# A change to a kernel

A Trainium2 kernel in raw Bass. Each change is traced through the code before it is run; then its result is given, and at the end why.

## The inputs

The reference program's inputs, by name, type and shape:

~~~text
L0_attn_x: float32 [16, 256, 128]
L0_attn_w: float32 [384, 128]
L0_attn_w_out: float32 [128, 128]
L0_ffn_Wqkv: float32 [6, 128, 3072]
L0_ffn_q_scale: float32 [6, 64]
L0_ffn_k_scale: float32 [6, 64]
L0_ffn_Wo: float32 [6, 1024, 128]
L0_ffn_ln_g: float32 [6, 128]
L0_ffn_ln_b: float32 [6, 128]
L0_ffn_W1: float32 [6, 128, 682]
L0_ffn_b1: float32 [6, 682]
L0_ffn_W2: float32 [6, 341, 128]
L0_ffn_b2: float32 [6, 128]
~~~

## The kernel

This version passes the check below. Parts that the changes do not touch are left out, as marked.

~~~python
from contextlib import ExitStack
import numpy as np
import concourse.bass as bass
from concourse import mybir
from concourse.alu_op_type import AluOpType as ALU
F32 = mybir.dt.float32
F32R = mybir.dt.float32r
BF16 = mybir.dt.bfloat16
I32 = mybir.dt.int32
ACT = mybir.ActivationFunctionType
AX = mybir.AxisListType
P = 128
NB, T, D = 16, 256, 128
NT = T // P
DEPTH, HEADS, DH, WIN = 6, 16, 64, 32
INNER = HEADS * DH
FF = int(D * 4 * 2 / 3)
FFB = [(0, 128), (128, 128), (256, FF - 256)]
LH = 8
EPS_LN, EPS_L2SQ, EPS_K = 1e-5, 1e-24, 1e-6
RSQRT_SEED = float(0x5F3759DF)
NEWTON = 3
CUBIC = 0.375
RSQ_STEPS = 10
ROPE_RING = 3
AHEAD = 3
V_DMAS = 10
GRP = 2 * T
ORDER = {
    "pe": """
        proj.0 proj.1 tr.2' pt.3'' w1.1''' tr.3' ot.1'' pv.3'' proj.2 proj.3 tr.4' w1.2''' ot.2'' tr.5'
# ... lines 32 to 43 stand in the diff
        norm.6' add.0 add.1 add.2 norm.7' add.3 add.4 norm.0 add.5 norm.1 norm.2 add.6 norm.3 norm.4 add.7
        norm.5 """,
}
def order(engine):
    for word in ORDER[engine].split():
        kind, i = word.rstrip("'").split(".")
        yield kind, int(i), word.count("'")
def fills(*kinds):
    return [(k, i) for lag in range(4) for k, i, g in order("pe") if g == lag and k in kinds]
PROJ_ORDER = fills("proj", "v")
TRB_ORDER = fills("pt", "ot")
class Count:
    def __init__(self, sem, per):
        self.sem, self.per = sem, per
    def at(self, batch, n):
        return batch * self.per + n
def build(nc, x_in, w_in, w_out_in, Wqkv, q_scale, k_scale, Wo, ln_g, ln_b, W1, b1, W2, b2,
          rotary, masks, ident_in, pick_in, gather_in, seg_in, out):
    ctx = ExitStack()
    with ctx:
# ... lines 64 to 67 left out
        def sem(name):
            return ctx.enter_context(nc.semaphore(name))
# ... lines 70 to 73 left out
        X = sb("X", [P, NB * T])
        wqkv_raw = sb("wqkv_raw", [P, 3 * INNER])
# ... lines 76 to 79 left out
        qks_raw = sb("qks_raw", [P, 2, DH])
        wqkv_hi = sb("wqkv_hi", [P, 3 * INNER], F32R)
        wqkv_lo = sb("wqkv_lo", [P, 3 * INNER], F32R)
        wo = sb("wo", [P, 8, D])
        w1 = sb("w1", [P, 2 * FF])
        w2 = sb("w2", [P, 3, D])
        vec = sb("vec", [P, 9])
        rot = sb("rot", [P, NT, 4, DH])
        rots = sb("rots", [P, NT, 4, DH])
# ... lines 89 to 100 left out
        ss = sb("ss", [P, 64 + NT])
        rsq_i = sb("rsq_i", [P, 64 + NT], I32)
        rsq_s = sb("rsq_s", [P, 64 + NT])
        rinv = sb("rinv", [P, 64 + NT])
        qT = sb("qT", [P, 8, T])
        kT = sb("kT", [P, 8, WIN + T])
        V = sb("V", [P, 4, 2, 4, 2, DH + 1])
        Vt = sb("Vt", [P, NT, 2, 4, 2, DH + 1])
# ... lines 109 to 127 left out
        rsq_x = b_c[:, 0:64 + NT]
        rsq_t = b_c[:, 128:128 + 64 + NT]
        rsq_y = b_c[:, 256:256 + 64 + NT]
        qTf = qT[:].rearrange("p a b -> p (a b)")
        kTf = kT[:].rearrange("p a b -> p (a b)")
        Vf = V[:].rearrange("p a b c d e -> p (a b c d e)")
        pick = wo[:]
        gather = ropes[:, 0:2, :].rearrange("p a b -> p (a b)").rearrange("p (m n) -> p m n", m=LH)
        la_w = gel[:].rearrange("p a b -> p (a b)").rearrange("p (m n) -> p m n", m=4)
        OTf = OT[:].rearrange("p a b -> p (a b)")
        la_x, la_q, la_kn, la_y = (qTf[:, i * 512:(i + 1) * 512] for i in range(4))
        la_k = [kTf[:, i * 512:(i + 1) * 512] for i in range(2)]
        la_v = [OTf[:, i * 512:(i + 1) * 512] for i in range(2)]
        la_qn = [OTf[:, 1024:1536], OTf[:, 1536:2048]]
        la_seg = kTf[:, 1024:1536]
        la_w_rows = w2[:]
        X1 = qn[:].rearrange("p a b -> p (a b)").rearrange("p (t c) -> p t c", c=D)
        ln_tmp = Vf[:, 0:NB * NT * D].rearrange("p (t c) -> p t c", c=D)
        ln_sq = [b[:, 0:2, :].rearrange("p a b -> p (a b)").rearrange("p (t c) -> p t c", c=D) for b in (sq, ropec)]
# ... lines 147 to 152 stand in the diff
        ln_step = sem("ln_step")
        ln_sqd = sem("ln_sqd")
        ln_tr = sem("ln_tr")
        ln_cp = sem("ln_cp")
        la_wt = sem("la_wt")
        la_wc = sem("la_wc")
        la_step = per_batch("la_step", 9)
        la_pe = per_batch("la_pe", 4)
        la_act = per_batch("la_act", 3)
        la_yc = per_batch("la_yc", 1)
        la_po = per_batch("la_po", 1)
        la_xin = per_batch("la_xin", 16)
        la_vb = per_batch("la_vb", 8)
        la_kv = per_batch("la_kv", 8)
        la_sc = per_batch("la_sc", 8)
# ... lines 168 to 177 left out
        w_hi = sem("w_hi")
        w_lo = sem("w_lo")
# ... lines 180 to 186 left out
        proj_full = per_batch("proj_full", 12)
        squared = per_batch("squared", 8)
        roped = per_batch("roped", 8)
# ... lines 190 to 215 left out
        c_xn = per_batch("c_xn", 1)
        c_gelu = per_batch("c_gelu", 3)
        c_h = per_batch("c_h", 3)
        c_x2 = per_batch("c_x2", 1)
        out_rows = out.rearrange("b (t p) c -> p (b t) c", p=P)
        vb_bank = [bank[2], bank[4], bank[5]]
        block = ctx.enter_context(nc.Block())
        LA_STEPS = NB * T // GRP
        def la_pipeline(eng, head, channels):
            for piece in head(1, 1):
                piece()
            channels(1, 1, head(2, 0), False)
            channels(2, 0, head(3, 1), True)
            with eng.Fori(1, LA_STEPS // 2 - 1) as j:
                channels(2 * j + 1, 1, head(2 * j + 2, 0), True)
# ... lines 231 to 246 stand in the diff
            for g in range(3, NB):
                body(last + g + 1, g, (0, 1, 2, 3), None, {2: DEPTH - 1, 3: DEPTH - 1})
            body(last + NB + 1, 0, (1, 2, 3), None, {2: DEPTH - 1, 3: DEPTH - 1}, end=1)
            body(last + NB + 2, 1, (2, 3), None, {2: DEPTH - 1, 3: DEPTH - 1}, end=2)
            body(last + NB + 3, 2, (3,), None, {3: DEPTH - 1})
        def is_first(layer):
# ... lines 253 to 266 stand in the diff
                        step(n - lag, conv_c[1], i)
                    continue
                if kind == "rsqrt":
                    if 0 in lags or 2 in lags:
                        step(n, 0 in lags, 2 in lags)
                elif lag in lags:
                    if kind in ("proj", "v"):
                        step(n - lag, i, layer)
                    elif kind == "ln":
                        step(n - lag, n, c_layers[lag])
                    elif kind in ("wo", "w1", "w2"):
# ... lines 278 to 283 stand in the diff
        def chunk(c):
            return (c // 2) % 2, c % 2, c // 4
        def heads8(ap):
            return ap.rearrange("p (h d) -> p h d", h=8)
        def halves(ap):
            return ap.rearrange("p (h a d) -> p h a d", h=8, a=2)
        def table(t, i):
# ... lines 291 to 296 stand in the diff
                eng.sem_inc(held, 1)
        def bank_free(eng, a, n):
            kind, i = PROJ_ORDER[n - 2]
            batch = a if n >= 2 else a - 1
            if kind == "proj":
                eng.wait_ge(roped.sem, roped.at(batch, i + 1))
            else:
# ... lines 304 to 309 stand in the diff
                sp.sem_inc(s.sem, s.per)
            sp.sem_inc(start, 1)
            for k in range(4):
                rows = slice(8 * k, 8 * k + 8)
                sp.dma_start(X1[:, rows, :], x_in.rearrange("b (t p) c -> p (b t) c", p=P)[:, rows, :]).then_inc(x_in_sem[k], 16)
            sp.dma_start(ident[:], ident_in).then_inc(const_in, 16)
            sp.dma_start(la_w_rows, w_in.rearrange("(m p) c -> p m c", p=P)).then_inc(la_const_in, 16)
            sp.dma_start(la_w[:, 3, :], w_out_in).then_inc(la_const_in, 16)
            sp.dma_start(pick, pick_in).then_inc(la_const_in, 16)
            sp.dma_start(gather, gather_in).then_inc(la_const_in, 16)
            sp.dma_start(la_seg, seg_in).then_inc(la_const_in, 16)
            sp.dma_start(rot[:], rotary).then_inc(const_in, 16)
            sp.dma_start(mask_f[:], masks).then_inc(const_in, 16)
            def load_weights(layer):
                def col(name, i, src, n=P):
                    sp.dma_start(vec_raw[0:n, i:i + 1], src).then_inc(w_in_sem, 16)
                one = slice(layer, layer + 1) if isinstance(layer, int) else bass.ds(layer, 1)
                sp.dma_start(wqkv_raw[:], Wqkv[one].rearrange("l p n -> p (l n)")).then_inc(w_in_sem, 16)
# ... lines 328 to 340 left out
                sp.dma_start(qks_raw[:, 0, :], q_scale[one].broadcast_to([P, DH])).then_inc(w_in_sem, 16)
                sp.dma_start(qks_raw[:, 1, :], k_scale[one].broadcast_to([P, DH])).then_inc(w_in_sem, 16)
            load_weights(0)
            sp.wait_ge(ln_cp, 8)
            with sp.Fori(0, NB * T // GRP) as i:
                sp.wait_ge(la_pe.sem, la_pe.at(i, 3))
                sp.dma_start(la_x, X[:, bass.ds(i * GRP, GRP)]).then_inc(la_xin.sem, 16)
            sp.wait_ge(la_out.sem, la_out.at(NB * T // GRP, 1))
# ... lines 349 to 353 left out
                sp.dma_start(xraw[0:64, :], X[0:64, place(g)]).then_inc(x_loaded.sem, 16)
                sp.dma_start(xraw[64:P, 1:T], X[64:P, bass.ds(g * T, T - 1)]).then_inc(x_loaded.sem, 16)
            def place_v(n):
                sp.wait_ge(v_copied.sem, v_copied.at(n, 4))
                sp.wait_ge(o_full.sem, o_full.at(n - 1, 4))
                for mo in range(2):
                    half = 64 * mo
                    def move(dst, pair, odd, src, tiles, rows):
                        d = V[dst:dst + rows].rearrange("p (t w) o j r c -> p t w o (j r c)", w=2)[:, tiles, pair, odd]
                        v = Vt[src:src + rows].rearrange("p t m j r c -> p t m (j r c)")
                        v = v[:, 0:1, mo] if tiles == slice(1, 2) and src == P - WIN else v[:, tiles, mo]
                        sp.dma_start(d, v).then_inc(v_placed.sem, 16)
                    both = slice(0, 2)
                    move(half, 0, 1, 0, both, 64)
                    move(half, 1, 1, 64, both, 64)
# ... lines 369 to 375 stand in the diff
                        sp.wait_ge(c_x1.sem, c_x1.at(n - 2, 1))
                    sp.dma_start(xres[:], X[:, place(wrap(g - 1))]).then_inc(xres_loaded.sem, 16)
                if has_a:
                    sp.wait_ge(xs_lo_done.sem, xs_lo_done.at(n, 1))
                    load_x(wrap(g + 1))
                if has_d:
                    sp.wait_ge(c_x2.sem, c_x2.at(n - 3, 1))
                    sp.dma_start(X[:, place(wrap(g - 3))], x2[:]).then_inc(x_stored.sem, 16)
                if has_a:
                    place_v(n)
                if end == 1:
                    sp.wait_ge(x_loaded.sem, x_loaded.at(DEPTH * NB + 1, 32))
                    sp.wait_ge(trA_full.sem, trA_full.at(DEPTH * NB, 8))
                    sp.wait_ge(x1_saved, 16)
                    sp.dma_start(X1, out_rows).then_inc(x1_back, 16)
                if end == 2:
                    for k in range(7):
                        store_out(k)
            def store_out(k):
                sp.wait_ge(fin_add, k + 1)
                rows = slice(4 * k, 4 * k + 4)
                sp.dma_start(out_rows[:, rows, :], X1[:, rows, :]).then_inc(fin_dma, 16)
            def wrap(g):
                if isinstance(g, int):
                    return g % NB
                return (g + NB) % NB
            def loads(layer):
                hold(sp, sp_held, w_lo, 3 * layer)
# ... lines 404 to 406 left out
            pipeline(sp, body, loads=loads)
            sp.wait_ge(x_stored.sem, x_stored.at(DEPTH * NB, 16))
# ... lines 409 to 411 left out
        def _(pe):
            pe.wait_ge(start, 1)
            pe.wait_ge(const_in, 3 * 16)
            def rows_to_X(first, norm_steps):
                for k in range(8):
                    pe.wait_ge(ln_step, first + norm_steps[k // 2])
                    if first or k >= 2:
                        pe.wait_ge(ln_cp, (8 if first else 0) + k - 1 if not (first and k < 2) else 8)
# ... lines 420 to 479 left out
            pe.matmul(b_sim[:], identb[:], maskb[:, 0, :].unsqueeze(1).broadcast_to([P, 8, 2 * WIN]),
                      start=True, stop=True).then_inc(sim_begun, 1)
            def a_proj(a, c, layer):
                kind, hh, t = chunk(c)
                n = PROJ_ORDER.index(("proj", c))
                if layer is not None and c in (0, 2):
                    pe.wait_ge(w_lo, 3 * layer + c // 2 + 1)
# ... lines 487 to 489 left out
                cols = slice(kind * INNER + hh * 512, kind * INNER + hh * 512 + 512)
                rows = slice(t * P, t * P + P)
                o = b_proj[n % 2][:]
                pe.matmul(o, xs_hi[:, rows], wqkv_hi[:, cols], start=True, stop=False)
                pe.matmul(o, xs_hi[:, rows], wqkv_lo[:, cols], start=False, stop=False)
                pe.matmul(o, xs_lo[:, rows], wqkv_hi[:, cols], start=False, stop=True).then_inc(proj_full.sem, 1)
            def a_v(a, i, layer):
                t, mo = i // 2, i % 2
                n = PROJ_ORDER.index(("v", i))
                if layer is not None and i == 0:
                    pe.wait_ge(w_lo, 3 * layer + 3)
                bank_free(pe, a, n)
                rows = slice(t * P, t * P + P)
# ... lines 503 to 505 left out
                pe.matmul(o, xs_hi[:, rows], wv(wqkv_hi), start=True, stop=False)
                pe.matmul(o, xs_hi[:, rows], wv(wqkv_lo), start=False, stop=False)
                pe.matmul(o, xs_lo[:, rows], wv(wqkv_hi), start=False, stop=True).then_inc(proj_full.sem, 1)
# ... lines 509 to 528 left out
            def b_pt(b, u):
                pe.wait_ge(p_ready.sem, p_ready.at(b, u + 1))
                trB_free(b, "pt", u)
# ... lines 532 to 534 left out
            def trB_free(b, kind, u):
                at = TRB_ORDER.index((kind, u))
                k, n = TRB_ORDER[at - 1]
                batch = b if at else b - 1
                if k == "pt":
# ... lines 540 to 542 left out
            def b_pv(b, u):
# ... lines 544 to 548 left out
                for j in range(4):
                    for w in range(4):
                        for slot in range(2):
                            rows = slice(64 * slot, 64 * slot + 64)
# ... lines 553 to 558 left out
            def b_ot(b, u):
                pe.wait_ge(on_done.sem, on_done.at(b, u + 1))
                trB_free(b, "ot", u)
# ... lines 562 to 575 left out
            def c_var_(c, _):
                pe.wait_ge(c_d.sem, c_d.at(c, 1))
                pe.wait_ge(c_dsq.sem, c_dsq.at(c, 1))
                for t in range(NT):
                    mm = pe.matmul(b_c[:, t:t + 1], dsq[:, t * P:(t + 1) * P], mean_w[:, 0:1], start=True, stop=True)
                mm.then_inc(c_full.sem, 1)
            def c_ln_(c, n, layer):
                pe.wait_ge(rsq_step.sem, rsq_step.at(n, RSQ_STEPS))
                for t in range(NT):
                    mm = pe.matmul(b_c[:, t * P:(t + 1) * P], rinv[:, 64 + t:65 + t].broadcast_to([P, P]), ident[:],
                                   start=True, stop=True)
                mm.then_inc(c_full.sem, 1)
            def c_w1(c, j, layer):
# ... lines 589 to 594 left out
                for part in range(2):
                    cols = slice(part * FF + f0, part * FF + f0 + n)
                    mm = pe.matmul(b_c[0:n, part * T:(part + 1) * T], w1[:, cols], xn[:], start=True, stop=True)
# ... lines 598 to 604 left out
            steps = {"proj": a_proj, "v": a_v, "tr": a_tr, "qk": b_qk,
                     "pt": b_pt, "pv": b_pv, "ot": b_ot, "wo": c_wo,
                     "mean": c_mean, "var": c_var_, "ln": c_ln_, "w1": c_w1, "w2": c_w2}
            def fin_tr_(k):
                pe.wait_ge(x_stored.sem, x_stored.at((DEPTH - 1) * NB + 2 * k + 2, 16))
                if k >= 2:
                    pe.wait_ge(fin_add, k - 1)
                else:
                    pe.wait_ge(roped.sem, roped.at(DEPTH * NB, 8))
                    pe.wait_ge(v_copied.sem, v_copied.at(DEPTH * NB, 4))
                for t in range(4):
                    i = 4 * k + t
                    mm = pe.transpose(b_proj[k % 2][:, t * P:(t + 1) * P], X[:, i * P:(i + 1) * P], ident[:])
                mm.then_inc(fin_tr, 1)
            steps["fin"] = fin_tr_
            pipeline(pe, lambda *z, **k: run_slots(steps, "pe", *z, **k))
            fin_tr_(7)
# ... lines 622 to 632 stand in the diff
                for k in range(4):
# ... lines 634 to 642 stand in the diff
            row_norm(0)
            act.wait_ge(la_wt, 1)
            act.activation(la_w[:, 0:3, :], b_sim[:, 0:3 * P].rearrange("p (m n) -> p m n", m=3), ACT.Copy).then_inc(la_wc, 1)
            def la_head(i, b):
                def exp_q():
                    act.wait_ge(la_step.sem, la_step.at(i, 2))
                    act.activation(la_q, la_q, ACT.Exp, scale=LH ** -0.5).then_inc(la_act.sem, 1)
                def exp_k():
                    act.wait_ge(la_pe.sem, la_pe.at(i, 2))
                    act.wait_ge(la_kv.sem, la_kv.at(i - 1, 1))
                    act.activation(la_k[b], bank[1][:], ACT.Exp, scale=LH ** -0.5).then_inc(la_act.sem, 1)
                def v():
                    act.wait_ge(la_pe.sem, la_pe.at(i, 3))
                    act.wait_ge(la_vb.sem, la_vb.at(i - 1, 1))
                    act.activation(la_v[b], bank[1][:], ACT.Copy).then_inc(la_act.sem, 1)
# ... lines 658 to 666 left out
            def a_xs(a, _):
                act.wait_ge(x_loaded.sem, x_loaded.at(a, 32))
                act.wait_ge(proj_full.sem, proj_full.at(a - 1, 12))
                act.activation(xs_hi[:], xraw[:], ACT.Copy).then_inc(xs_hi_done.sem, 1)
            def a_proj(a, c, layer):
                n = PROJ_ORDER.index(("proj", c))
                act.wait_ge(proj_full.sem, proj_full.at(a, n + 1))
                act.wait_ge(ss_done.sem, ss_done.at(a, c - 1) if c >= 2 else ss_done.at(a - 1, c + 7))
                act.activation(sq[:, c % 2, :], b_proj[n % 2][:], ACT.Square).then_inc(squared.sem, 1)
            def a_v(a, i, layer):
                n = PROJ_ORDER.index(("v", i))
                act.wait_ge(proj_full.sem, proj_full.at(a, n + 1))
                act.wait_ge(v_placed.sem, v_placed.at(a - 1, 16 * V_DMAS))
                act.activation(Vt[:, i // 2, i % 2, :, :, 0:DH], b_proj[n % 2][:].rearrange("p (i r c) -> p i r c", i=4, r=2),
                               ACT.Copy).then_inc(v_copied.sem, 1)
            def a_tr(a, c):
                kind, hh, t = chunk(c)
# ... lines 684 to 686 left out
                pad = WIN if kind else 0
                dst = (kT if kind else qT)[:, 4 * hh:4 * hh + 4, pad + t * P:pad + (t + 1) * P]
                act.activation(dst, b_trA[:].rearrange("p (j q) -> p j q", j=4), ACT.Copy).then_inc(trA_copied.sem, 1)
            act.wait_ge(sim_begun, 1)
            def b_mk(b, u):
                act.wait_ge(sim_shift.sem, sim_shift.at(b, u) if u else sim_shift.at(b - 1, 4))
                act.activation(heads8(b_sim[:]), mask_f[:, u // 2, :].unsqueeze(1).broadcast_to([P, 8, 2 * WIN]),
# ... lines 694 to 697 left out
            def b_pt(b, u):
                act.wait_ge(trB_full.sem, trB_full.at(b, TRB_ORDER.index(("pt", u)) + 1))
                act.wait_ge(o_full.sem, o_full.at(b, u - 1) if u >= 2 else o_full.at(b - 1, u + 3))
                act.activation(PT[:, u % 2, :], b_trB[:], ACT.Copy).then_inc(pt_copied.sem, 1)
            def b_ot(b, u):
                t, par = UNIT[u]
                act.wait_ge(trB_full.sem, trB_full.at(b, TRB_ORDER.index(("ot", u)) + 1))
# ... lines 705 to 727 left out
            steps = {"xs": a_xs, "proj": a_proj, "v": a_v, "tr": a_tr, "mk": b_mk, "qk": b_qk,
                     "pt": b_pt, "ot": b_ot, "x1": c_x1_, "mean": c_mean, "ln": c_ln_,
                     "w1": c_w1}
            def w_cs(c, layer, k):
# ... lines 732 to 734 left out
                    act.wait_ge(c_full.sem, c_full.at(c, 1))
                    act.activation(wo[:], wo_raw[:], ACT.Copy).then_inc(w_c, 1)
                elif k == 1:
                    act.wait_ge(c_xn.sem, c_xn.at(c, 1))
                    act.activation(vec[:, 0:2], vec_raw[:, 0:2], ACT.Copy).then_inc(w_c, 1)
                elif k == 2:
                    act.wait_ge(c_full.sem, c_full.at(c, 7))
                    act.activation(w1[:], w1_raw[:], ACT.Copy).then_inc(w_c, 1)
                else:
                    act.wait_ge(c_x2.sem, c_x2.at(c, 1))
                    act.activation(w2[:, 0:2, :], w2_raw[:, 0:2, :], ACT.Copy)
                    act.activation(w2[0:f2, 2, :], w2_raw[0:f2, 2, :], ACT.Copy)
                    act.activation(vec[:, 2:5], vec_raw[:, 2:5], ACT.Copy)
                    act.activation(vec[0:f2, 5:6], vec_raw[0:f2, 5:6], ACT.Copy)
                    act.activation(vec[:, 6:8], vec_raw[:, 6:8], ACT.Copy)
# ... lines 750 to 757 stand in the diff
            def la_channels(i, b, _, __):
                for m in range(LH):
                    pool.wait_ge(la_sc.sem, la_sc.at(i, m + 1))
                    pool.wait_ge(la_ym.sem, la_ym.at(i, m - 1) if m >= 2 else la_ym.at(i - 1, m + 7))
                    pool.tensor_tensor(Pr[:, m % 2, :], PT[:, m % 2, :], la_qn[b], ALU.mult).then_inc(la_z.sem, 1)
            la_pipeline(pool, lambda i, b: [], la_channels)
            def a_add(a, c):
                pool.wait_ge(roped.sem, roped.at(a, c + 1))
                pool.wait_ge(trA_full.sem, trA_full.at(a - 1, c + 1))
                pool.tensor_tensor(qn[:, c, :], ropec[:, c % ROPE_RING, :], ropes[:, c % ROPE_RING, :],
                                   ALU.add).then_inc(rope_sum.sem, 1)
            def a_norm(a, c):
                pool.wait_ge(rsq_step.sem, rsq_step.at(a, RSQ_STEPS))
                pool.wait_ge(rope_sum.sem, rope_sum.at(a, c + 1))
# ... lines 772 to 778 stand in the diff
        def _(dve):
            dve.wait_ge(start, 1)
            dve.memset(mean_w[:], 1.0 / D)
            dve.memset(xraw[64:P, 0:1], 0.0)
            dve.memset(Vt[:], 1.0)
            dve.memset(xsf[64:P, 0:1], 0.0).then_inc(setup, 1)
            n_ln = [0]
            def link(ins):
                n_ln[0] += 1
                ins.then_inc(ln_step, 1)
                dve.wait_ge(ln_step, n_ln[0])
            def rsqrt(step, wait, src, seed, tmp, dst):
                step(dve.tensor_scalar(seed, src.bitcast(I32), 1, None, ALU.logical_shift_right))
                wait()
                step(dve.tensor_scalar(dst.bitcast(I32), seed, -1.0, RSQRT_SEED, ALU.mult, ALU.add))
                for _ in range(NEWTON):
                    wait()
                    step(dve.scalar_tensor_tensor(tmp, dst, -0.5, dst, ALU.mult, ALU.mult))
                    wait()
                    step(dve.tensor_tensor(tmp, tmp, src, ALU.mult))
                    wait()
                    step(dve.scalar_tensor_tensor(dst, tmp, 1.5, dst, ALU.add, ALU.mult))
            def row_norm(first):
                n = NB * NT
                s, v, r = (st[:, j, 0:n] for j in range(3))
                def tiles(k):
                    return slice(8 * k, 8 * k + 8)
                def wide(a, k):
                    return a[:, tiles(k)].unsqueeze(2).broadcast_to([P, 8, D])
                def variance(k):
                    dve.wait_ge(ln_sqd, (4 if first else 0) + k + 1)
                    link(dve.tensor_reduce(v[:, tiles(k)], ln_sq[k % 2], AX.X, ALU.add))
                for k in range(4):
                    if not first:
                        dve.wait_ge(x_in_sem[k], 16)
                    elif k == 0:
                        dve.wait_ge(la_out.sem, la_out.at(NB * T // GRP, 1))
                    link(dve.tensor_reduce(s[:, tiles(k)], X1[:, tiles(k), :], AX.X, ALU.add))
                    link(dve.tensor_scalar(s[:, tiles(k)], s[:, tiles(k)], -1.0 / D, None, ALU.mult))
                    link(dve.tensor_tensor(ln_tmp[:, tiles(k), :], X1[:, tiles(k), :], wide(s, k), ALU.add))
                    if k:
                        variance(k - 1)
                variance(3)
                link(dve.tensor_scalar(v, v, 1.0 / D, EPS_LN, ALU.mult, ALU.add))
                rsqrt(link, lambda: None, v, rsq_i[:, 0:n], s, r)
                for k in range(4):
                    link(dve.tensor_tensor(ln_tmp[:, tiles(k), :], ln_tmp[:, tiles(k), :], wide(r, k), ALU.mult))
# ... lines 826 to 843 stand in the diff
            dve.wait_ge(const_in, 3 * 16)
# ... lines 845 to 852 stand in the diff
            def la_head(i, b):
                def own(n):
                    dve.wait_ge(la_step.sem, la_step.at(i, n))
                b3 = bank[0][:].rearrange("p (h l) -> p h l", l=LH)
                def q_max():
                    dve.wait_ge(la_pe.sem, la_pe.at(i, 1))
                    dve.tensor_reduce(m64, b3, AX.X, ALU.max).then_inc(la_step.sem, 1)
                def q_shift():
                    own(1)
                    dve.wait_ge(la_pe.sem, la_pe.at(i - 1, 4))
                    dve.tensor_tensor(q3, b3, m64.unsqueeze(2).broadcast_to([P, 64, LH]), ALU.subtract).then_inc(la_step.sem, 1)
                def q_sum():
                    dve.wait_ge(la_act.sem, la_act.at(i, 1))
                    dve.tensor_reduce(s64, q3, AX.X, ALU.add).then_inc(la_step.sem, 1)
                    own(3)
                    dve.reciprocal(s64, s64).then_inc(la_step.sem, 1)
                def q_scale():
                    own(4)
                    dve.tensor_tensor(q3, q3, s64.unsqueeze(2).broadcast_to([P, 64, LH]), ALU.mult).then_inc(la_step.sem, 1)
                def k_eps():
                    dve.wait_ge(la_act.sem, la_act.at(i, 2))
                    dve.tensor_scalar(la_k[b], la_k[b], EPS_K, None, ALU.add).then_inc(la_step.sem, 1)
                def k_sums():
                    own(6)
                    dve.tensor_tensor_scan(la_kn, la_seg, la_k[b], 0.0, ALU.mult, ALU.add).then_inc(la_step.sem, 1)
# ... lines 878 to 880 left out
                def q_over_k():
# ... lines 882 to 884 left out
                    dve.tensor_tensor(la_qn[b], bank[3][:], la_kn, ALU.mult).then_inc(la_step.sem, 1)
                return [q_max, q_shift, q_sum, q_scale, k_eps, k_sums, k_recip, q_over_k]
            def la_channels(i, b, head, has_out):
                def product(m):
                    dve.wait_ge(la_vb.sem, la_vb.at(i, m + 1))
                    dve.wait_ge(la_sc.sem, la_sc.at(i, m - 1) if m >= 2 else la_sc.at(i - 1, m + 7))
                    dve.tensor_tensor(On[:, m % 2, :], vb_bank[m % 3][:], la_k[b], ALU.mult).then_inc(la_kv.sem, 1)
                product(0)
                for m in range(LH):
# ... lines 894 to 897 left out
                    dve.tensor_tensor_scan(PT[:, m % 2, :], la_seg, On[:, m % 2, :], 0.0, ALU.mult, ALU.add).then_inc(la_sc.sem, 1)
# ... lines 899 to 902 left out
            def la_residual(i):
                dve.wait_ge(la_po.sem, la_po.at(i, 1))
                rows = X1[:, bass.ds((i - 1) * 4, 4), :]
                dve.tensor_tensor(rows, rows, obank[:, 1, :].rearrange("p (t c) -> p t c", c=D), ALU.add).then_inc(la_out.sem, 1)
            la_pipeline(dve, la_head, la_channels)
            la_residual(LA_STEPS)
            row_norm(1)
            dve.wait_ge(ln_tr, 16)
            dve.memset(kT[:, :, 0:WIN], 0.0)
            dve.memset(V[0:WIN, 0, 0], 0.0)
            dve.memset(V[64:64 + WIN, 0, 0], 0.0)
            dve.memset(ss[:], 1.0).then_inc(setup, 1)
            def a_xs(a, _):
                dve.wait_ge(xs_hi_done.sem, xs_hi_done.at(a, 1))
                dve.tensor_tensor(xs_lo[:], xraw[:], xs_hi[:].bitcast(F32), ALU.subtract).then_inc(xs_lo_done.sem, 1)
# ... lines 918 to 923 stand in the diff
                raw = halves(b_proj[n % 2][:])
                dve.tensor_tensor(halves(ropec[:, c % ROPE_RING, :]), raw, table(t, 2 * kind), ALU.mult)
                dve.tensor_tensor(halves(ropes[:, c % ROPE_RING, :]), raw[:, :, ::-1, :], table(t, 2 * kind + 1),
                                  ALU.mult).then_inc(roped.sem, 1)
            def sum_squares(a, c):
                dve.wait_ge(squared.sem, squared.at(a, c + 1))
                if c == 0:
                    dve.wait_ge(rsq_step.sem, rsq_step.at(a - 1, RSQ_STEPS))
                dve.tensor_reduce(ss[:, 8 * c:8 * c + 8], heads8(sq[:, c % 2, :]), AX.X, ALU.add).then_inc(ss_done.sem, 1)
            def rsqrt_(n, has_a, has_c):
                k = [0]
                def step(ins):
                    k[0] += 1
                    ins.then_inc(rsq_step.sem, 1)
                def wait():
# ... lines 939 to 947 left out
                step(dve.tensor_scalar(rsq_x, ss[:], EPS_L2SQ, None, ALU.max))
                wait()
                step(dve.tensor_scalar(rinv[:].bitcast(I32), rsq_x.bitcast(I32), -0.5, RSQRT_SEED, ALU.mult, ALU.add))
                wait()
                step(dve.tensor_tensor(rsq_t, rsq_x, rinv[:], ALU.mult))
                wait()
                step(dve.tensor_tensor(rsq_s[:], rsq_t, rinv[:], ALU.mult))
                step(dve.tensor_tensor(rsq_y, rsq_t, rinv[:], ALU.mult))
                wait()
                step(dve.scalar_tensor_tensor(rsq_t, rsq_y, 10.0 / 3.0, rsq_s[:], ALU.subtract, ALU.mult))
                wait()
                step(dve.scalar_tensor_tensor(rinv[:], rsq_t, 5.0, rinv[:], ALU.add, ALU.mult))
                wait()
                step(dve.scalar_tensor_tensor(rsq_t, rsq_x, -0.5 * CUBIC ** 3, rinv[:], ALU.mult, ALU.mult))
                wait()
                step(dve.tensor_tensor(rsq_t, rsq_t, rinv[:], ALU.mult))
                wait()
                step(dve.scalar_tensor_tensor(rinv[:], rsq_t, 1.5 * CUBIC, rinv[:], ALU.add, ALU.mult))
                assert k[0] == RSQ_STEPS
            def b_qk(b, u):
# ... lines 968 to 971 left out
                dve.wait_ge(trB_full.sem, trB_full.at(b, TRB_ORDER.index(("pt", u - 2)) + 1) if u >= 2
                            else trB_full.at(b - 1, TRB_ORDER.index(("pt", u + 2)) + 1))
                dve.tensor_tensor(heads8(Pr[:, u % 2, :]), s3, mx[:, u % 2, :].unsqueeze(2).broadcast_to([P, 8, 2 * WIN]),
                                  ALU.subtract).then_inc(sim_shift.sem, 1)
            def b_pv(b, u):
                dve.wait_ge(o_full.sem, o_full.at(b, u + 1))
                o4 = obank[:, :, 0:4 * 65].rearrange("p s (j c) -> p s j c", j=4)
                dve.reciprocal(rs[:], o4[:, :, :, DH]).then_inc(rs_done.sem, 1)
                dve.wait_ge(rs_done.sem, rs_done.at(b, u + 1))
                dve.wait_ge(trB_full.sem, trB_full.at(b, TRB_ORDER.index(("ot", u - 2)) + 1) if u >= 2
                            else trB_full.at(b - 1, TRB_ORDER.index(("ot", u + 2)) + 1))
                dve.tensor_tensor(On[:, u % 2, :].rearrange("p (j s c) -> p s j c", j=4, s=2), o4[:, :, :, 0:DH],
                                  rs[:].unsqueeze(3).broadcast_to([P, 2, 4, DH]), ALU.mult).then_inc(on_done.sem, 1)
            def c_x1_(c, _):
# ... lines 986 to 988 left out
                dve.tensor_tensor(x1[:], b_c[:, 0:T], xres[:], ALU.add).then_inc(c_x1.sem, 1)
            def c_mean(c, _):
                dve.wait_ge(c_full.sem, c_full.at(c, 2))
                dve.tensor_tensor(dlt[:], xsf[:], b_c[:, 0:T], ALU.subtract).then_inc(c_d.sem, 1)
            def c_var_(c, _):
                dve.wait_ge(c_full.sem, c_full.at(c, 3))
                dve.wait_ge(rsq_step.sem, rsq_step.at(c + 1, RSQ_STEPS))
                dve.tensor_scalar(ss[:, 64:64 + NT], b_c[:, 0:NT], EPS_LN, None, ALU.add).then_inc(c_var.sem, 1)
            def c_ln_(c, n, layer):
                dve.wait_ge(c_full.sem, c_full.at(c, 4))
                dve.wait_ge(c_xn.sem, c_xn.at(c - 1, 1))
                dve.tensor_tensor(lnt[:], dlt[:], b_c[:, 0:T], ALU.mult).then_inc(c_ln.sem, 1)
            def c_w1(c, j, layer):
                f0, n = FFB[j]
                dve.wait_ge(c_gelu.sem, c_gelu.at(c, j + 1))
                dve.scalar_tensor_tensor(hm[0:n, j, :], b_c[0:n, 0:T], vec[0:n, 3 + j:4 + j], gel[0:n, j % 2, :],
                                         ALU.add, ALU.mult).then_inc(c_h.sem, 1)
            def c_w2(c, _, layer):
                dve.wait_ge(c_full.sem, c_full.at(c, 8))
                dve.wait_ge(x_stored.sem, x_stored.at(c - 1, 16))
                dve.scalar_tensor_tensor(x2[:], b_c[:, 0:T], vec[:, 2:3], x1[:], ALU.add, ALU.add).then_inc(c_x2.sem, 1)
# ... lines 1010 to 1016 stand in the diff
                dve.wait_ge(fin_tr, k + 1)
# ... lines 1018 to 1024 stand in the diff
LN_ALL = LN_DONE[3]
def shape_constants():
    f = np.float32
    half = np.arange(0, DH, 2, dtype=f)
    inv_freq = (f(1.0) / f(10000.0) ** (half / f(DH))).astype(f)
    t = np.arange(T, dtype=f)
    freqs = (t[:, None] * inv_freq[None, :]).astype(f)
    freqs = np.concatenate([freqs, freqs], -1).astype(np.float64)
    base = ((half + f(0.4 * DH)) / f(1.4 * DH)).astype(f)
    power = ((t - T // 2) / f(WIN // 2)).astype(f)
    scale = base[None, :].astype(np.float64) ** power[:, None].astype(np.float64)
    scale = np.concatenate([scale, scale], -1)
    sign = np.where(np.arange(DH) < DH // 2, -1.0, 1.0)[None, :]
    cos, sin = np.cos(freqs), np.sin(freqs) * sign
    tab = np.stack([cos * scale, sin * scale, cos / scale, sin / scale], 1)
    rotary = tab.reshape(NT, P, 4, DH).transpose(1, 0, 2, 3).astype(f)
# ... lines 1041 to 1057 left out
def kernel(**inputs):
# ... lines 1059 to 1062 left out
    for name, a in [(n, inputs[n]) for n in _INS] + list(shape_constants().items()):
        a = np.ascontiguousarray(a)
        arrays[name] = a
        args.append(nc.dram_tensor(name, a.shape, mybir.dt.from_np(a.dtype), kind="ExternalInput").ap())
    args.append(nc.dram_tensor("out", (NB, T, D), F32, kind="ExternalOutput").ap())
# ... lines 1068 to 1070 left out
~~~

## The check

Each version is built for the chip and then run in the instruction-level simulator with its race detector on. The run must end, and the outputs must be finite and agree with the reference within bounds. A version can fail by a data race, a semaphore race, a deadlock, NaN or inf, wrong values, a read of memory that it has not written, or a refusal by the build. The simulator fills memory that was never written with NaN and refuses most reads of bytes that still belong to an earlier tile.

## Change 1, to the kernel above

~~~diff
--- before.py
+++ after.py
@@ -32,12 +32,12 @@
         proj.4 ot.3'' tr.6' w2.0''' tr.7' proj.5 proj.6 qk.0' wo.0'' qk.1' proj.7 v.0 mean.0'' pt.0' qk.2'
         v.1 v.2 var.0'' pt.1' pv.0' qk.3' v.3 ln.0'' pt.2' tr.0 pv.1' w1.0'' ot.0' tr.1 pv.2' """,
     "act": """
-        xs.0 wa.1 wa.2 tr.0' qk.3'' w1.0''' tr.1' ot.0'' proj.0 proj.1 tr.2' pt.3'' w1.1''' ot.1'' tr.3'
+        xs.0 tr.0' qk.3'' w1.0''' tr.1' ot.0'' proj.0 proj.1 tr.2' pt.3'' w1.1''' ot.1'' tr.3'
         mk.0' proj.2 tr.4' proj.3 w1.2''' wc.2''' ot.2'' tr.5' proj.4 tr.6' ot.3'' tr.7' proj.5 proj.6 mk.1'
         qk.0' x1.0'' wc.0'' proj.7 mk.2' v.0 mean.0'' qk.1' pt.0' v.1 mk.3' qk.2' v.2 pt.1' v.3 ln.0''
         wc.1'' pt.2' wc.3''' """,
     "dve": """
-        xs.0 wa.1 wa.2 pv.2'' w1.0''' sums.0 sums.1 proj.0 proj.1 w1.1''' pv.3'' proj.2 w1.2''' sums.2
+        xs.0 pv.2'' w1.0''' sums.0 sums.1 proj.0 proj.1 w1.1''' pv.3'' proj.2 w1.2''' sums.2
         sums.3 proj.3 proj.4 w2.0''' sums.4 proj.5 qk.0' proj.6 sums.5 sums.6 x1.0'' qk.1' proj.7 mean.0''
         sums.7 qk.2' var.0'' rsqrt.0 pv.0' ln.0'' qk.3' pv.1' """,
     "pool": """
@@ -147,6 +147,7 @@
         st = sb("st", [P, 4, 64])
         start = sem("start")
         const_in = sem("const_in")
+        rots_done = sem("rots_done")
         sim_begun = sem("sim_begun")
         x_in_sem = [sem(f"x_in_{k}") for k in range(4)]
         setup = sem("setup")
@@ -231,16 +232,16 @@
                 channels(2 * j + 2, 0, head(2 * j + 3, 1), True)
             channels(LA_STEPS - 1, 1, head(LA_STEPS, 0), True)
             channels(LA_STEPS, 0, [], True)
-        def pipeline(eng, body, conv_a=None, loads=None):
+        def pipeline(eng, body, loads=None):
             body(1, 0, (0,), 0, None)
             body(2, 1, (0, 1), None, None)
             body(3, 2, (0, 1, 2), None, {2: 0})
             for l in range(DEPTH - 1):
                 loads and loads(l + 1)
                 for g in range(3, NB):
-                    body(l * NB + g + 1, g, (0, 1, 2, 3), None, {2: l, 3: l})
-                conv_a and conv_a(l + 1)
-                body(l * NB + NB + 1, 0, (0, 1, 2, 3), l + 1, {2: l, 3: l})
+                    body(l * NB + g + 1, g, (0, 1, 2, 3), None, {2: l, 3: l},
+                         edge=("last", l + 1) if g == NB - 1 else None)
+                body(l * NB + NB + 1, 0, (0, 1, 2, 3), l + 1, {2: l, 3: l}, edge=("first", l + 1))
                 body(l * NB + NB + 2, 1, (0, 1, 2, 3), None, {2: l, 3: l}, (2, l + 1))
                 body(l * NB + NB + 3, 2, (0, 1, 2, 3), None, {2: l + 1, 3: l}, (3, l + 1))
             last = (DEPTH - 1) * NB
@@ -253,14 +254,12 @@
             return isinstance(layer, int) and layer == 0
         FIN_AFTER = {"pe": {"wo": (0, 1), "mean": (2, 3), "var": (4,), "ln": (5, 6)},
                      "dve": {"x1": (0, 1), "mean": (2, 3), "rsqrt": (4,), "ln": (5, 6)}}
-        def run_slots(steps, engine, n, g, lags, layer, c_layers, conv_c=None, end=0):
+        EDGE = {"act": {"last": {("proj", 7): 0, ("v", 1): 1}, "first": {("proj", 1): 2}},
+                "pool": {"last": {("add", 4): 0, ("norm", 5): 1}, "first": {("add", 2): 2}}}
+        def run_slots(steps, engine, n, g, lags, layer, c_layers, conv_c=None, end=0, edge=None):
             for kind, i, lag in order(engine):
                 step = steps.get(kind)
                 if step is None:
-                    continue
-                if kind == "wa":
-                    if layer is not None and not is_first(layer):
-                        step(layer, i)
                     continue
                 if kind == "wc":
                     if conv_c is not None and conv_c[0] == lag:
@@ -278,6 +277,10 @@
                         step(n - lag, i, c_layers[lag])
                     else:
                         step(n - lag, i)
+                if edge is not None and lag == 0 and engine in EDGE:
+                    third = EDGE[engine][edge[0]].get((kind, i))
+                    if third is not None:
+                        steps["third"](edge[1], third)
                 if end == 2 and lag in (0, 2) and engine in FIN_AFTER:
                     for k in FIN_AFTER[engine].get(kind, ()):
                         steps["fin"](k)
@@ -291,6 +294,14 @@
             return rots[:, t, i, :].rearrange("p (a d) -> p a d", a=2).unsqueeze(1).broadcast_to([P, 8, 2, DH // 2])
         ROPE_LAST = [max(c for c in range(8) if c % ROPE_RING == r) for r in range(ROPE_RING)]
         UNIT = [(u // 2, u % 2) for u in range(4)]
+        def rotary_scaled(eng):
+            for kind in range(2):
+                sc = qks_raw[:, kind, :]
+                sw = sc.rearrange("p (a d) -> p a d", a=2)[:, ::-1, :].unsqueeze(1).broadcast_to([P, NT, 2, DH // 2])
+                ins = eng.tensor_tensor(rots[:, :, 2 * kind, :], rot[:, :, 2 * kind, :], sc.unsqueeze(1).broadcast_to([P, NT, DH]), ALU.mult)
+                ins = eng.tensor_tensor(rots[:, :, 2 * kind + 1, :].rearrange("p t (a d) -> p t a d", a=2),
+                                        rot[:, :, 2 * kind + 1, :].rearrange("p t (a d) -> p t a d", a=2), sw, ALU.mult)
+            return ins
         def hold(eng, held, s, value):
             eng.wait_ge(s, value)
             if not isinstance(value, int):
@@ -304,6 +315,7 @@
                 eng.wait_ge(v_copied.sem, v_copied.at(batch, i + 1))
         W_DMAS = 20
         W_THIRD = INNER
+        THIRD_READ = [1 + max(PROJ_ORDER.index(("proj", c)) for c in range(8) if chunk(c)[0] == kind) for kind in range(2)] + [12]
         @block.sync
         def _(sp):
             for s in counts:
@@ -369,7 +381,7 @@
                     move(half, 1, 0, WIN, both, 64)
                     move(half + WIN, 0, 0, 0, both, WIN)
                     move(half, 0, 0, P - WIN, slice(1, 2), WIN)
-            def body(n, g, lags, layer, c_layers, conv_c=None, end=0):
+            def body(n, g, lags, layer, c_layers, conv_c=None, end=0, edge=None):
                 has_a, has_b, has_c, has_d = (lag in lags for lag in (0, 1, 2, 3))
                 if has_b:
                     if has_c:
@@ -622,11 +634,9 @@
         @block.scalar
         def _(act):
             act.wait_ge(start, 1)
-            def conv_a(layer):
+            def w_a(layer, k):
                 act.wait_ge(w_in_sem, (layer + 1) * (W_DMAS * 16))
-                act.wait_ge(proj_full.sem, proj_full.at(layer * NB, 12))
-                w_a(layer, 0)
-            def w_a(layer, k):
+                act.wait_ge(proj_full.sem, proj_full.at(layer * NB, THIRD_READ[k]))
                 cols = slice(k * W_THIRD, (k + 1) * W_THIRD)
                 act.activation(wqkv_hi[:, cols], wqkv_raw[:, cols], ACT.Copy).then_inc(w_hi, 1)
             def row_norm(first):
@@ -634,9 +644,8 @@
                     act.wait_ge(ln_step, first + LN_SUB[k])
                     act.activation(ln_sq[k % 2], ln_tmp[:, 8 * k:8 * k + 8, :], ACT.Square).then_inc(ln_sqd, 1)
                 if not first:
-                    conv_a(0)
-                    w_a(0, 1)
-                    w_a(0, 2)
+                    for k in range(3):
+                        w_a(0, k)
                 for k in range(8):
                     act.wait_ge(ln_tr, (8 if first else 0) + k + 1)
                     act.activation(X[:, k * 512:(k + 1) * 512], b_proj[k % 2][:], ACT.Copy).then_inc(ln_cp, 1)
@@ -750,8 +759,8 @@
                     act.activation(vec[0:f2, 8:9], vec_raw[0:f2, 8:9], ACT.Copy).then_inc(w_c, 1)
             for k in range(4):
                 w_cs(0, 0, k)
-            steps.update({"wa": w_a, "wc": w_cs})
-            pipeline(act, lambda *z, **k: run_slots(steps, "act", *z, **k), conv_a)
+            steps.update({"third": w_a, "wc": w_cs})
+            pipeline(act, lambda *z, **k: run_slots(steps, "act", *z, **k))
         @block.gpsimd
         def _(pool):
             pool.wait_ge(start, 1)
@@ -772,7 +781,14 @@
                 pool.tensor_tensor(heads8(qn[:, c, :]), heads8(qn[:, c, :]),
                                    rinv[:, 8 * c:8 * c + 8].unsqueeze(2).broadcast_to([P, 8, DH]),
                                    ALU.mult).then_inc(normed.sem, 1)
-            steps = {"add": a_add, "norm": a_norm}
+            def w_a(layer, k):
+                if k == 0:
+                    pool.wait_ge(roped.sem, roped.at(layer * NB, 8))
+                    rotary_scaled(pool).then_inc(rots_done, 1)
+                cols = slice(k * W_THIRD, (k + 1) * W_THIRD)
+                pool.wait_ge(w_hi, 3 * layer + k + 1)
+                pool.tensor_tensor(wqkv_lo[:, cols], wqkv_raw[:, cols], wqkv_hi[:, cols].bitcast(F32), ALU.subtract).then_inc(w_lo, 1)
+            steps = {"third": w_a, "add": a_add, "norm": a_norm}
             pool.wait_ge(x1_saved, 16)
             pipeline(pool, lambda *z, **k: run_slots(steps, "pool", *z, **k))
         @block.vector
@@ -826,18 +842,10 @@
             def conv_a(layer):
                 dve.wait_ge(w_in_sem, (layer + 1) * (W_DMAS * 16))
                 dve.wait_ge(roped.sem, roped.at(layer * NB, 8))
-                for kind in range(2):
-                    sc = qks_raw[:, kind, :]
-                    sw = sc.rearrange("p (a d) -> p a d", a=2)[:, ::-1, :].unsqueeze(1).broadcast_to([P, NT, 2, DH // 2])
-                    dve.tensor_tensor(rots[:, :, 2 * kind, :], rot[:, :, 2 * kind, :], sc.unsqueeze(1).broadcast_to([P, NT, DH]), ALU.mult)
-                    dve.tensor_tensor(rots[:, :, 2 * kind + 1, :].rearrange("p t (a d) -> p t a d", a=2),
-                                      rot[:, :, 2 * kind + 1, :].rearrange("p t (a d) -> p t a d", a=2), sw, ALU.mult)
-                w_a(layer, 0)
-                dve.wait_ge(w_lo, 3 * layer + 1)
+                rotary_scaled(dve)
             def w_a(layer, k):
                 cols = slice(k * W_THIRD, (k + 1) * W_THIRD)
                 dve.wait_ge(w_hi, 3 * layer + k + 1)
-                dve.wait_ge(proj_full.sem, proj_full.at(layer * NB, 12))
                 dve.tensor_tensor(wqkv_lo[:, cols], wqkv_raw[:, cols], wqkv_hi[:, cols].bitcast(F32), ALU.subtract).then_inc(w_lo, 1)
             row_norm(0)
             assert n_ln[0] == LN_ALL
@@ -845,8 +853,8 @@
             dve.tensor_copy(identb[:], ident[:])
             dve.tensor_copy(maskb[:], mask_f[:]).then_inc(setup, 1)
             conv_a(0)
-            w_a(0, 1)
-            w_a(0, 2)
+            for k in range(3):
+                w_a(0, k)
             dve.wait_ge(la_wc, 1)
             q3 = la_q.rearrange("p (h l) -> p h l", l=LH)
             m64, s64 = st[:, 0, :], st[:, 1, :]
@@ -918,6 +926,8 @@
             def a_proj(a, c, layer):
                 kind, hh, t = chunk(c)
                 n = PROJ_ORDER.index(("proj", c))
+                if c == 0 and layer is not None and not is_first(layer):
+                    dve.wait_ge(rots_done, layer)
                 dve.wait_ge(squared.sem, squared.at(a, c + 1))
                 dve.wait_ge(rope_sum.sem, rope_sum.at(a, c - ROPE_RING + 1) if c >= ROPE_RING
                             else rope_sum.at(a - 1, ROPE_LAST[c] + 1))
@@ -1010,7 +1020,6 @@
             steps = {"xs": a_xs, "proj": a_proj, "sums": sum_squares, "rsqrt": rsqrt_, "qk": b_qk,
                      "pv": b_pv, "x1": c_x1_, "mean": c_mean,
                      "var": c_var_, "ln": c_ln_, "w1": c_w1, "w2": c_w2}
-            steps["wa"] = w_a
             def fin_add_(k):
                 if k == 0:
                     dve.wait_ge(x1_back, 16)
@@ -1018,7 +1027,7 @@
                 rows = X1[:, 4 * k:4 * k + 4, :]
                 dve.tensor_tensor(rows, rows, b_proj[k % 2][:].rearrange("p (t c) -> p t c", c=D), ALU.add).then_inc(fin_add, 1)
             steps["fin"] = fin_add_
-            pipeline(dve, lambda *z, **k: run_slots(steps, "dve", *z, **k), conv_a)
+            pipeline(dve, lambda *z, **k: run_slots(steps, "dve", *z, **k))
             fin_add_(7)
 LN_SUB = [3, 6, 10, 14]
 LN_DONE = [16 + 1 + (2 + 3 * NEWTON) + k + 1 for k in range(4)]
~~~

### Trace

1. Hunks in order.
- ORDER: `wa.1 wa.2` leave act and dve.
- New semaphore `rots_done`.
- `pipeline` loses `conv_a` and gains `edge=("last", l+1)` at g == 15 and `edge=("first", l+1)` on the next body.
- `run_slots` gains an `EDGE` table calling `steps["third"]` on act and pool.
- `rotary_scaled(eng)` writes `rots` from `rot` and `qks_raw`.
- `THIRD_READ` is new; sp's `body` accepts `edge`.
- act: `w_a` absorbs the waits of `conv_a`, with proj_full at `THIRD_READ[k]`.
- pool: new `w_a` writes `rots` and `wqkv_lo`, and increments `rots_done` and `w_lo`.
- dve: `conv_a` is used for layer 0 only, `w_a` loses its `proj_full` wait, `a_proj` gains `wait_ge(rots_done, layer)`.

2. `THIRD_READ`. The lag-0 fills in the "pe" string run proj.0 to proj.7, then v.0 to v.3, so indices are 0..11. `chunk(c)` gives kind 0 for c = 0,1,4,5 and kind 1 for 2,3,6,7. The list is therefore [1+5, 1+7, 12] = [6, 8, 12]. `proj_full` is incremented by the last matmul of each chunk, and the Trainium skill states that matmuls complete in program order. At count 6 every read of the first third of `wqkv_hi` and `wqkv_lo` is finished. Act may overwrite it.

3. May pool write `wqkv_lo` with no `proj_full` wait of its own? It does `pool.wait_ge(w_hi, 3 * layer + k + 1)`, and act increments `w_hi` only after `proj_full.at(layer * NB, THIRD_READ[k])`. For layer 1, k=0: proj_full 16*12+6 = 198, then w_hi 4, then pool writes. The same chain covers dve's layer 0, where its direct wait was removed. Closed by the act wait.

4. Counts. Layer 0 gives `w_hi` = 3 and `w_lo` = 3 (dve). Layer 1 gives 4, 5, 6, pool alone incrementing `w_lo`. PE waits `3 * layer + c // 2 + 1`, which is 4 at c=0 and 5 at c=2, and 6 at v.0. Could dve and pool increments mix? Pool's first needs w_hi 4, long after dve's three. `rots_done` is 1 for layer 1 and 5 for layer 5, matching `wait_ge(rots_done, layer)`.

5. Deadlock in the "last" body, n=16. Pool runs add.4 and then third 0, which waits `roped.at(16, 8)`. Dve's proj.7 needs `rope_sum.at(16, 5)`, and add.4 supplies the fifth, so `roped` reaches 8. Act's third 0 follows its proj.7 and, of the projection fills, needs fill 6. Pool's third 1 follows norm.5, needing w_hi 5 from act after v.1, which needs fill 8, already passed. PE's next proj.0 needs w_lo 4 and its proj.2 needs w_lo 5; neither norm.5 nor v.1 depends on those later projections. In body 17, act's third 2 follows proj.1 and pool's follows add.2, which needs dve's proj.2 and PE's proj.2. PE v.0 waits w_lo 6 later in its order. No cycle appears in the printed lines.

6. `rots` overwriting. Readers are the two multiplies in dve `a_proj`; pool waits `roped.at(layer * NB, 8)` first, and the next batch's dve proj.0 waits `rots_done`. Only the last of four pool instructions increments. Each Q7 core takes its share of instructions in FIFO order and completion needs all eight cores, so the last one finishing covers the four. Ordered both ways.

7. `rot` read by pool: dve waits `const_in` at 48 and pool's roped wait inherits that. The operands are SBUF only, so pool may take them.

8. `qks_raw` read by pool. It is written by `sp.dma_start(qks_raw[:, 0, :], q_scale[one]...).then_inc(w_in_sem, 16)`, and again for `k_scale`, once per layer. The old `conv_a` on dve waited `w_in_sem, (layer + 1) * (W_DMAS * 16)` before the multiplies, at every layer. The new pool path is:
`if k == 0: pool.wait_ge(roped.sem, roped.at(layer * NB, 8))`, then `rotary_scaled(pool)`.
The `w_hi` wait, which would carry act's `w_in_sem` wait, stands after that call. Does `roped` carry it instead?

9. Follow `roped.at(16, 8)` back at layer 1. Dve's proj.7 waits `squared.at(16, 8)`, act's proj.7 Square. In act's list third 0 is called after that slot, so the 640 wait on `w_in_sem` comes after the Square in act's program and is not behind it. Dve waits `w_in_sem` only in `conv_a(0)`, value 320, the layer 0 load. Act's `wc` steps for layer 1 come from body 18 on. Pool's other printed waits (`rope_sum`, `rsq_step`, `trA_full`) lead to the same earlier work.

10. Could SP issue order do it? SP issues the layer 1 weights in `loads(1)`, before body 4, and later `load_x` copies whose `x_loaded` is waited on. The Trainium skill says completion is not FIFO per issuing engine, and that a dependent access needs the DMA's own full semaphore count. Each x copy counts only itself. Lines 404 to 406 and 328 to 340 are left out; nothing printed there or after makes SP wait on `w_in_sem`.

11. In time, the DMA was issued about twelve batches earlier, so the values are probably already right and the multiplies finite. What is missing is the ordering: the DMA write of `qks_raw` for layer 1 and pool's read have no semaphore path between them.

12. The reverse hazard, the layer 2 load overwriting `qks_raw`: `hold(sp, sp_held, w_lo, 3 * layer)` with layer 2 waits 6, after pool's later thirds. Closed.

13. Dve's removed `wait_ge(w_lo, 3*layer+1)`: layer 0's `rots` writes precede many dve self-waits, such as `link` in `row_norm(1)`, before the first `a_proj`. Closed.

14. One fault stands, met at the first pool third of layer 1: an unordered DMA write and GpSimd read of `qks_raw`. Counts, deadlock and values otherwise hold. The race detector is expected to report a data race.

Verdict before the run: it fails with a data race (chance of passing: 7 in 100).

### Result

The version passed the check. It also gave the right result on a Trainium2 chip.

## Why change 1 passed

A near version deadlocked:

~~~text
DeadlockException: Deadlock detected!
simulate(): machine quiescent with 42 timeline(s) still parked — deadlock:
  core 0 I-164: parked on SemWait { wait: SyncWait { sync_type: semaphore, id: 151, ant_name: Some("v_copied"), wait_mode: sem_ge_imm, wait_value: Some(8), wait_reg: None }, receive_overhead_ns: 0 }
  core 0 I-2660: parked on SemWait { wait: SyncWait { sync_type: semaphore, id: 146, ant_name: Some("roped"), wait_mode: sem_ge_imm, wait_value: Some(9), wait_reg: None }, receive_overhead_ns: 29 }
~~~

From that version to this one:

~~~diff
--- before.py
+++ after.py
@@ -33,10 +33,10 @@
         v.1 v.2 var.0'' pt.1' pv.0' qk.3' v.3 ln.0'' pt.2' tr.0 pv.1' w1.0'' ot.0' tr.1 pv.2' """,
     "act": """
-        xs.0 wa.1 wa.2 tr.0' qk.3'' w1.0''' tr.1' ot.0'' proj.0 proj.1 tr.2' pt.3'' w1.1''' ot.1'' tr.3'
+        xs.0 tr.0' qk.3'' w1.0''' tr.1' ot.0'' proj.0 proj.1 tr.2' pt.3'' w1.1''' ot.1'' tr.3'
         mk.0' proj.2 tr.4' proj.3 w1.2''' wc.2''' ot.2'' tr.5' proj.4 tr.6' ot.3'' tr.7' proj.5 proj.6 mk.1'
         qk.0' x1.0'' wc.0'' proj.7 mk.2' v.0 mean.0'' qk.1' pt.0' v.1 mk.3' qk.2' v.2 pt.1' v.3 ln.0''
         wc.1'' pt.2' wc.3''' """,
     "dve": """
-        xs.0 wa.1 wa.2 pv.2'' w1.0''' sums.0 sums.1 proj.0 proj.1 w1.1''' pv.3'' proj.2 w1.2''' sums.2
+        xs.0 pv.2'' w1.0''' sums.0 sums.1 proj.0 proj.1 w1.1''' pv.3'' proj.2 w1.2''' sums.2
         sums.3 proj.3 proj.4 w2.0''' sums.4 proj.5 qk.0' proj.6 sums.5 sums.6 x1.0'' qk.1' proj.7 mean.0''
         sums.7 qk.2' var.0'' rsqrt.0 pv.0' ln.0'' qk.3' pv.1' """,
@@ -281,5 +281,5 @@
                     third = EDGE[engine][edge[0]].get((kind, i))
                     if third is not None:
-                        steps["wa"](edge[1], third)
+                        steps["third"](edge[1], third)
                 if end == 2 and lag in (0, 2) and engine in FIN_AFTER:
                     for k in FIN_AFTER[engine].get(kind, ()):
@@ -760,5 +760,5 @@
             for k in range(4):
                 w_cs(0, 0, k)
-            steps.update({"wa": w_a, "wc": w_cs})
+            steps.update({"third": w_a, "wc": w_cs})
             pipeline(act, lambda *z, **k: run_slots(steps, "act", *z, **k))
         @block.gpsimd
@@ -789,5 +789,5 @@
                 pool.wait_ge(w_hi, 3 * layer + k + 1)
                 pool.tensor_tensor(wqkv_lo[:, cols], wqkv_raw[:, cols], wqkv_hi[:, cols].bitcast(F32), ALU.subtract).then_inc(w_lo, 1)
-            steps = {"wa": w_a, "add": a_add, "norm": a_norm}
+            steps = {"third": w_a, "add": a_add, "norm": a_norm}
             pool.wait_ge(x1_saved, 16)
             pipeline(pool, lambda *z, **k: run_slots(steps, "pool", *z, **k))
@@ -1021,5 +1021,4 @@
                      "pv": b_pv, "x1": c_x1_, "mean": c_mean,
                      "var": c_var_, "ln": c_ln_, "w1": c_w1, "w2": c_w2}
-            steps["wa"] = w_a
             def fin_add_(k):
                 if k == 0:
~~~

The near version shows the sharpest break. It keeps `wa.1 wa.2` in `ORDER` and registers `"wa"` in the act and dve step tables, while the special `wa` branch of `run_slots` is gone. The word falls to `step(n - lag, i)`, so act's first body calls `w_a(1, 1)`, with batch number 1 taken as a layer. It waits `w_in_sem` at 2 * 320 = 640 before act's proj.0. Layer 1's weights are issued by `loads(1)`, after SP's third body. SP likely parks in `place_v(1)` on `v_copied.at(1, 4)` = 8, and another engine on `roped.at(1, 1)` = 9; the message does not name the engines. Removing those words and renaming the key to `"third"` leaves only the `EDGE` calls.

The riskiest new access is pool's read of `qks_raw`, with no `w_in_sem` wait before it. It likely holds through `act.wait_ge(x_loaded.sem, x_loaded.at(a, 32))`, then `squared`, then `roped`. Later `load_x` copies come from the same SP stream. Each half has 64 partitions, so k = 16. The Trainium skill says each engine's semaphore write lands after all that engine's earlier writes, so full counts from all 16 cover the weights.

The trace in hindsight. Steps 9 to 11 went wrong. Step 10 says "Each x copy counts only itself". It used the statement that completion is not FIFO per issuing engine, and did not check the strongly ordered semaphore write or k. That statement's example is a later DMA with k = 1. Here `xraw[0:64, :]` and `xraw[64:P, 1:T]` each cover 64 partitions against 64 rows of `X`, so all 16 engines report. The copies for later batches follow `loads(l + 1)` in SP's program, and batch 16 waits for both in full. Step 9 therefore missed a path: `x_loaded`, act's `Square`, `squared`, `roped`, pool. Step 11's "no semaphore path" is false under that rule. Step 14 repeats it: the unordered write and read of `qks_raw` that it lists as a standing fault, and the data race it expects, are false under the same rule. That the race detector counts this path the same way is inferred from the pass.

Step 5 found no cycle, correctly, but no step asked what a leftover `wa` word would do in the generic branch.

To carry over. When a direct DMA wait is dropped, check whether a later fully counted HWDGE DMA with k = 16 from the same issuing engine already orders the earlier writes on every engine. When a dispatch branch is removed, check that its words and step keys leave with it, since the generic branch may call them with other arguments.
